# A change to a kernel

A Trainium2 kernel in raw Bass. Each change is traced through the code before it is run; then its result is given, and at the end why.

## The inputs

From the reference program:

~~~python
kernel_name = 'mk_xattn_ffn_d2_seqx_r8_12bbb5'
~~~

The reference program's inputs, by name, type and shape:

~~~text
x: float32 [4, 512, 128]
ctx_1024: float32 [4, 32, 128]
L0_xattn_ln_m_g: float32 [128]
L0_xattn_ln_m_b: float32 [128]
L0_xattn_ln_l_g: float32 [128]
L0_xattn_ln_l_b: float32 [128]
L0_xattn_Wq: float32 [128, 1024]
L0_xattn_Wkv: float32 [128, 2048]
L0_xattn_Wout: float32 [1024, 128]
L0_ffn_router_w: float32 [128, 8]
L0_ffn_router_b: float32 [8]
L0_ffn_w1: float32 [8, 128, 1024]
L0_ffn_w2: float32 [8, 512, 128]
L1_xattn_w_q: float32 [128, 128]
L1_xattn_w_kv: float32 [128, 16]
L1_xattn_w_concat: float32 [128, 128]
L1_ffn_Wr: float32 [128, 8]
L1_ffn_Wg: float32 [8, 128, 256]
L1_ffn_Wu: float32 [8, 128, 256]
L1_ffn_Wd: float32 [8, 256, 128]
~~~

## The kernel

This version passes the check below. Parts that the changes do not touch are left out, as marked.

~~~python
from contextlib import ExitStack
import concourse.bass as bass
from concourse import mybir
F32 = mybir.dt.float32
F32R = mybir.dt.float32r
I32 = mybir.dt.int32
U32 = mybir.dt.uint32
ALU = mybir.AluOpType
ACT = mybir.ActivationFunctionType
AX = mybir.AxisListType
P = 128
BANK = 512
EPS = 1e-5
class Steps:
    def __init__(self, sem, names):
        self.sem, self.names = sem, names
    def at(self, run, name):
        return self.sem, run * len(self.names) + self.names.index(name) + 1
def rounds(background, order, steps, lanes):
    for _ in range(steps):
        for job in background[:lanes]:
            try:
                name = next(job)
            except StopIteration:
                background.remove(job)
                continue
            if name is not None:
                order.append(name)
def build(nc, x, ctx, lnm_g, lnm_b, lnl_g, lnl_b, Wq, Wkv, Wout, rw, rb, w1, w2, cq, ckv, cc, Wr, Wg, Wu, Wd, out):
    B, S, D = x.shape
    M = ctx.shape[1]
    INNER = Wq.shape[1]
    DH = 64
    H = INNER // DH
    E = rw.shape[1]
    F_B = w2.shape[1]
    F_D = Wd.shape[1]
    HC = 16
    DC = D // HC
    TPB = S // P
    NT = B * TPB
    KT = S // P
    TOPS_OF = TPB + 1
    PAIRS = H // 2
    N = B * S
    ROW = D + 2
    TILES_B = (N - E) // P + E
    TILES_D = (2 * N - E) // P + E
    KNOWN = [(B - 1, B), (2, 3, B)]
    FIRST = [(0, *(-(-((w + 1) * k * S - E * (P - 1)) // P) - w for k in KNOWN[w][:-1])) for w in range(2)]
    EARLY = [FIRST[0][1], FIRST[1][1]]
    LAG = (1, 2)
    GROUP = 4
    RING = 12
    OTS = GROUP + 2
    ALL = B * PAIRS
    assert D == P and B * M == P and S == BANK and HC * M == BANK
    with ExitStack() as stack:
        def sb(name, *shape, dt=F32):
            return stack.enter_context(nc.sbuf_tensor(name, [P, *shape], dt))
        def sem(name):
            return stack.enter_context(nc.semaphore(name))
        X = sb("X", NT, D)
        NRM = sb("NRM", TPB, ROW)
        WC = sb("WC", 4, D)
        WKREP = WC[:, 3, :]
        CTX, CTXN, CT = (WC[:, i, :] for i in range(3))
        STATS = sb("STATS", B, TPB, 6)
        MV = sb("MV", B, TPB, 2)
        RSTD = sb("RSTD", B, TPB)
        NMR = sb("NMR", B, TPB)
        MINUS_HALF = sb("MINUS_HALF", TPB)
        IDENT = sb("IDENT", P)
        ONES = sb("ONES", P)
        GAINS = sb("GAINS", 4)
        GROWS = WC[0:4, 3, :]
        XT = sb("XT", S)
        CTH = sb("CTH", P, dt=F32R)
        CTL = sb("CTL", P, dt=F32R)
        CTRAW = sb("CTRAW", P)
        WOUT = sb("WOUT", PAIRS, D)
        KCH = sb("KCH", PAIRS, P, dt=F32R)
        KCF = sb("KCF", PAIRS, P)
        TOPS = sb("TOPS", TPB, 2, 2)
        TOPT = sb("TOPT", P)
        OWN_TILE = sb("OWN_TILE", TPB)
        MINUS = sb("MINUS", P, dt=F32R)
        with ExitStack() as queries:
            QF = queries.enter_context(nc.sbuf_tensor("QF", [P, GROUP, S], F32))
            TOPROW = queries.enter_context(nc.sbuf_tensor("TOPROW", [P, GROUP, S], F32R))
        BIG = sb("BIG", 3, KT * INNER)
        V = BIG[:, 1:3, :].rearrange("p k (t n) -> p k t n", t=KT)
        VC = sb("VC", B, PAIRS // GROUP, P)
        PT = sb("PT", 4, KT, S)
        PTT = PT[:, :, :, :].rearrange("p a k n -> p (a k n)").rearrange("p (r t h n) -> p r t h n", r=2, t=KT, h=2)
        PTC = sb("PTC", 2, 2, S)
        WA = PT[:, 0:2, :, :].rearrange("p a k n -> p (a k n)")[:, 0:3 * INNER]
        PSUMS = sb("PSUMS", 2, 2, S)
        ROWS_F = sb("ROWS_F", GROUP + 1, 32)
        REC = sb("REC", S)
        RECS = sb("RECS", S, dt=F32R)
        SPREAD_F = PT[:, 2, 0, :].rearrange("p (a n) -> p a n", a=GROUP)
        MINUS_F = PT[:, 2, 1, 0:P]
        SPREAD = sb("SPREAD", GROUP, P, dt=F32R)
        OT = sb("OT", OTS, S)
        RW = sb("RW", 2, E)
        RB = sb("RB", E)
        RBT = RB[:, :].unsqueeze(1).broadcast_to([P, TPB, E])
        TIE = sb("TIE", TPB, E)
        ROUT = sb("ROUT", 2, 6, TPB, E)
        RSM = sb("RSM", 2, 8, TPB)
        PLACE = sb("PLACE", 2, 3, TPB, E)
        SLOT = sb("SLOT", 2, 2, TPB, dt=I32)
        RUN = sb("RUN", 2, NT + 1, E)
        LOWER = sb("LOWER", P)
        TOKEN = sb("TOKEN", 2 * NT)
        EMPTY = sb("EMPTY", ROW)
        LIST_ROWS = [E * N + TILES_B * P, E * N + TILES_D * P]
        NUMBERS = [sb(f"NUMBERS_{w}", LIST_ROWS[i] // P, dt=I32)[:, :] for i, w in enumerate("bd")]
        LIN = sb("LIN", E * NT)
        INCL = sb("INCL", E, E)
        TAB = sb("TAB", 4, E)
        ROW_OF = sb("ROW_OF", TILES_D, dt=I32)
        DONE = sb("DONE", E)
        NEXT = sb("NEXT", E)
        LINB = sb("LINB", TILES_D)
        W_OF = sb("W_OF", TILES_D, dt=I32)
        KREP = PT[:, 1, 0, 0:P]
        VREP = sb("VREP", B, DC)
        with ExitStack() as first:
            def sb1(name, *shape):
                return first.enter_context(nc.sbuf_tensor(name, [P, *shape], F32R))
            WH = sb1("WH", 3, INNER)
            WL = sb1("WL", 3, INNER)
            XTH = sb1("XTH", 2, S)
            XTL = sb1("XTL", 2, S)
            QH = sb1("QH", 2, S)
            QL = sb1("QL", 2, S)
            KH = sb1("KH", 2, S)
            KL = sb1("KL", 2, S)
        W2ALL = sb("W2ALL", E * F_B)
        SIL = sb("SIL", 3, BANK)
        XGT = sb("XGT", 3, P)
        XG = sb("XG", RING, ROW)
        PASSED = sb("PASSED", TILES_D, E)
        SHIFT = sb("SHIFT", TILES_D, E)
        HAS = sb("HAS", E, NT)
        TAB8 = sb("TAB8", E, E)
        LINROW = sb("LINROW", 2, TILES_D)
        WS = sb("WS", 4, BANK)
        YS = sb("YS", 8, P)
        CMASK = sb("CMASK", HC)
        CMASK4 = sb("CMASK4", 4)
        CTREP = PT[:, 0, 2, :].rearrange("p (b c k) -> p b c k", b=B, c=4)
        C_BUFS = PTC[:, :, :, :].rearrange("p a b n -> p (a b n)")
        KBD = C_BUFS[:, 0:B * P].rearrange("p (b h k) -> p b h k", b=B, h=4)
        TOPC = C_BUFS[:, BANK:2 * BANK].rearrange("p (t c n) -> p t c n", t=TPB, c=4)
        TOPROWC = C_BUFS[:, 2 * BANK:3 * BANK]
        MINUSC = C_BUFS[:, 3 * BANK:3 * BANK + P]
        VBD = C_BUFS[:, 3 * BANK + P:3 * BANK + P + B * 32].rearrange("p (b n) -> p b n", b=B)
        SUMBD = C_BUFS[:, 3 * BANK + P + B * 32:3 * BANK + P + (B + 1) * 32]
        PSUM = stack.enter_context(nc.psum_tensor("PSUM", [P, 8, BANK], F32))
        W1G, W1U = BIG[:, 0, :], BIG[:, 1, :]
        WGUALL = BIG[:, 0, :]
        WDALL = BIG[:, 1, 0:E * 2 * F_D]
        INTS = [PSUMS[:, 0, i, 0:E * NT].bitcast(I32) for i in range(2)]
        TOKEN_INTS = PSUMS[:, 0, 0, E * NT:E * NT + NT].bitcast(I32)
        NORMS = [BIG[:, 2, i * TPB * ROW:(i + 1) * TPB * ROW] for i in range(2 * B - 1)]
        NORM = [NORMS[b].rearrange("p (t n) -> p t n", t=TPB) for b in range(B)]
        NORM2 = [NORMS[B + b].rearrange("p (t n) -> p t n", t=TPB) for b in range(B - 1)] + [NRM[:, :, :]]
        FEAT = [OT[:, b, :] for b in range(B)]
        QT = [NORMS[b][:, 0:S] for b in range(B)]
        OC = PSUMS[:, :, 0, :]
        def dram(name, rows, width):
            return nc.dram_tensor(name, [rows, width], F32, kind="Internal").ap()
        LIST = [dram("lists_b", E * N + TILES_B * P, ROW), dram("lists_d", E * N + TILES_D * P, ROW)]
        RES = [dram("results_b", N + LIST_ROWS[0], D), dram("results_d", 2 * N + LIST_ROWS[1], D)]
# ... lines 178 to 190 left out
        CONST = Steps(sem("consts"), ["ident0", "ident", "half", "ones", "empty", "numbers", "topt", "minus0", "rows0", "spread0",
# ... lines 192 to 199 left out
        RUN_OF = {name: i for i, name in enumerate(runs)}
        LN = Steps(sem("ln"), ["stats", "aggr"])
        LNP = Steps(sem("ln_pool"), ["eps", "less", "rstd", "bias"])
        s_nrm = sem("normed")
        LNB = [Steps(sem(f"ln_{b}"), ["stats", "aggr"]) for b in range(B)]
        LNBP = [Steps(sem(f"ln_pool_{b}"), ["eps", "less", "rstd", "bias"]) for b in range(B)]
# ... lines 206 to 210 left out
        TURN_OF = {name: i + 1 for i, name in enumerate(turns)}
        s_tr = sem("lane_turned")
        CTD = Steps(sem("ctx_dve"), ["ct", "low", "raw"])
        s_cth = sem("ctx_high")
        XTD = Steps(sem("features_dve"), ["feat", "low"])
# ... lines 216 to 218 left out
        s_spread = sem("spread")
        s_kc, s_kch, s_kcf = sem("context_keys"), sem("context_keys_high"), sem("context_keys_kept")
        s_vctx, s_vc = sem("v_ctx"), sem("v_ctx_kept")
        s_vp, s_v = sem("values"), sem("values_kept")
        s_qk, s_qkh, s_qkl = sem("queries_keys"), sem("qk_high"), sem("qk_low")
        s_top, s_max, s_comb = sem("top_scores"), sem("half_max"), sem("row_max")
        s_topt, s_toprow = sem("max_turned"), sem("max_rows")
        s_sc, s_exp = sem("scores"), sem("exps")
        s_ps = sem("key_tiles_added")
        s_pv, s_ot = sem("pv"), sem("ot_kept")
# ... lines 229 to 242 left out
        TABLES = Steps(sem("tables"), ["has", "used", "mul", "shift", "incl", "incl2", "passed", "moved", "row", "row_of",
                                       "exp", "w_of"])
        EARLY_TABLES = Steps(sem("early_tables"), ["has", "used", "mul", "shift", "incl", "incl2", "passed", "moved", "row",
                                                   "row_of", "exp", "w_of", "done", "next", "base"])
        MID_TABLES = Steps(sem("mid_tables"), EARLY_TABLES.names)
# ... lines 248 to 252 left out
        CMASKS = Steps(sem("masks"), ["one", "from", "head", "topc", "minus0", "minus1", "minus2", "minus3", "minus4"])
        CD = Steps(sem("kv_dve"), ["wk", "ctrep", "krep", "vrep", "mask4"])
        CP = Steps(sem("kv_pe"), ["k", "v"])
        s_kb, s_vb = sem("kb"), sem("vb")
        s_taken = [sem("taken_b"), sem("taken_d")]
        CPP = [Steps(sem(f"c_pe{b}"), ["turn", "q", "top", "topturn", "scores", "sums", "pv", "made"]) for b in range(B)]
        CPA = [Steps(sem(f"c_act{b}"), ["feat", "q", "toprow", "exp0", "exp1"]) for b in range(B)]
        CPD = [Steps(sem(f"c_dve{b}"), ["top0", "top1", "rec", "normed"]) for b in range(B)]
        s_cadd = sem("c_added")
        TAKES_BANKS = {"values", "context_values", "qk", "top", "max_turn", "scores", "context_scores", "context_sums", "spread", "out", "a_turn", "r0_turn", "r0_logits", "r0_run"}
        ITERATION = (
            "E A B PC CA0 C CA1 O0 ADD CS V qk p0 p1 t0 s0 t1 p2 t2 D s1 t3 p3 t4 P0 P2 s2 s3 rows mt O1 OUT "
            "O2 O3").split()
        beside = [{} for _ in range(ALL + 1)]
        def put(i, at, name, a):
            beside[i].setdefault(at, []).append((name, a))
        for g in range(2 * B):
            put(GROUP * g + GROUP - 1, "CS", "context_scores", g)
# ... lines 271 to 302 left out
                put(i + 6, "B", "r0_logits", b - 1)
                put(i + 6, "C", "r0_top", b - 1)
                put(i + 7, "A", "r0_hot", b - 1)
                put(i + 7, "D", "r0_run", b - 1)
        first_top = [("top", (0, c)) for c in range(TOPS_OF)]
        order = [("qk", 0), ("context_keys", 1)] + first_top[0:2] + [("values", (0, 0))] + first_top[2:4] + [("values", (0, 1))]
        order += first_top[4:] + [("max_turn", 0), ("context_kept", 1), ("counters", 0)]
        instead = [[("values", (0, 2))], [], [("values", (0, 3))], [("context_values", 0), ("spread_rounded", 0)]]
        for i in range(ALL):
            for at in ITERATION:
                if at[0] == "s":
                    order.append(("scores", (i, int(at[1]))))
                elif at in ("qk", "mt") and i + 1 < ALL:
                    order.append(("qk" if at == "qk" else "max_turn", i + 1))
                elif at[0] == "t" and i + 1 < ALL:
                    order.append(("top", (i + 1, int(at[1]))))
                elif at[0] == "p":
                    order += [("pv", (i - 1, int(at[1])))] if i else instead[int(at[1])]
                elif at == "rows" and i and i % 2 == 0:
                    order.append(("rows", i - 1))
                else:
                    order += beside[i].get(at, [])
        last = 2 * B - 1
        for at in ITERATION:
# ... lines 327 to 340 left out
        order_a, place, out_at, sums_at = [], 0, {}, {}
# ... lines 342 to 355 left out
        SCORED = {step: i + 1 for i, step in enumerate(scored)}
        def scores_of(i):
            return SCORED["scores", (i, KT - 1)]
        def context_of(g):
            return SCORED["context_scores", g]
        order_c = [(step.rstrip("0123"), int(step[-1])) for step in (
# ... lines 362 to 368 left out
        def rows_done(which, b):
            return s_sent[which][b % 2], 16 * TPB * (which + 1) * (b // 2 + 1)
        def over_e(v):
            return v.unsqueeze(2).broadcast_to([P, TPB, E])
        def stage(which):
            FF, tiles = (F_B, TILES_B) if which == 0 else (F_D, TILES_D)
            return FF, tiles, 0 if which == 0 else TILES_B
        HIDT = WS
        def tables_of(which, j):
            level = FIRST[which].index(j)
            steps = (EARLY_TABLES, MID_TABLES)[level] if level < len(FIRST[which]) - 1 else TABLES
            return steps, which if steps is not MID_TABLES else 0
        def table_made(which, j, name):
            steps, run = tables_of(which, j)
            return steps.at(run, name)
        def tile_banks(which, j):
            if which == 0:
                return (3 if j == 1 else 7, (2, 0)[j % 2], (6, 5)[j % 2]) if j < EARLY[0] else (6 + j % 2, (2, 0)[j % 2], 4 + j % 2)
            return (6, 5)[j] if j < 2 else 7, j % 3, (6, 3)[j % 2], 4 + j % 2
        def fetched(g):
            return s_x[g % 8], 16 * (g // 8 + 1)
        def scattered(g):
            return s_y[g % 8], 16 * (g // 8 + 1)
# ... lines 392 to 430 left out
            def gates_of(first, end):
                sp.dma_start(W1G.rearrange("p (e n) -> p e n", e=E)[:, first:end, :],
                             w1[first:end, :, 0:F_B].rearrange("e p n -> p e n")).then_inc(ld_w1, 16)
# ... lines 434 to 547 left out
            def send(which, b, rows, parts):
                for k, t in parts:
                    pool.indirect_dma_start(
                        LIST[which], bass.IndirectOffsetOnAxis(ap=SLOT[:, b % 2, k, t:t + 1].bitcast(U32), axis=0),
                        rows[k][:, t, :], None).then_inc(s_sent[which][b % 2], 16)
            def scatter(which, j):
                g = stage(which)[2] + j
                pool.wait_ge(s_ysc, g + 1)
                pool.indirect_dma_start(
                    RES[which], bass.IndirectOffsetOnAxis(ap=XG[:, g % RING, D:D + 1].bitcast(U32), axis=0),
                    YS[:, g % 8, :], None).then_inc(s_y[g % 8], 16)
# ... lines 559 to 627 left out
        def scalar_program(act):
            def normalise(run, j, src, dst, n, made=LNP, normed=s_nrm):
                act.wait_ge(*made.at(run, "bias"))
                for t in range(n):
                    last = act.activation(dst(t), src(t), ACT.Identity, scale=RSTD[:, j, t:t + 1], bias=NMR[:, j, t:t + 1])
                last.then_inc(normed, 1)
            def x_of(b):
                return lambda t: X[:, b * TPB + t, :]
            def nrm(t):
                return NRM[:, t, 0:D]
            normalise(RUN_OF["ctx"], 1, lambda t: CTX, lambda t: CTXN, 1)
            def round_weights(w, ld):
                act.wait_ge(ld, 16)
                act.activation(WH[:, w, :], WA[:, w * INNER:(w + 1) * INNER], ACT.Copy).then_inc(s_wh, 1)
            def round_context_keys(part):
                act.wait_ge(s_kc, part + 1)
                act.activation(KCH[:, part * GROUP:(part + 1) * GROUP, :].rearrange("p n m -> p (n m)"), PSUM[:, 7 - part, :],
                               ACT.Copy).then_inc(s_kch, 1)
            def keep_weights(j):
                if j in (0, EARLY[0]):
                    act.wait_ge(*(TABLES if j else EARLY_TABLES).at(0, "w_of"))
                if j == 0:
                    act.wait_ge(ld_w1, 48)
                if j >= 2:
                    act.wait_ge(s_gu, j - 1)
                at = act.value_load(W_OF[0:1, j:j + 1], min_val=0, max_val=(E - 1) * BANK)
                act.activation(WS[:, 2 * (j % 2):2 * (j % 2) + 2, :], BIG[:, 0:2, bass.ds(at, BANK)], ACT.Copy).then_inc(s_ws, 1)
            def silu(which, j):
                FF, n_tiles, before = stage(which)
                g = before + j
                act.wait_ge(s_gu, g + 1)
                if which == 0 and j >= 3 or which == 1 and j < 3:
                    act.wait_ge(s_dn, g - 2)
                act.activation(SIL[:, g % 3, 0:FF], PSUM[:, tile_banks(which, j)[1], 0:FF], ACT.Silu).then_inc(s_sil, 1)
            def keep_hidden(j):
                g = TILES_B + j
                act.wait_ge(s_th, j + 1)
                act.activation(HIDT[:, j % 4, 0:F_D], PSUM[:, tile_banks(1, j)[3], 0:F_D], ACT.Copy).then_inc(s_ht, 1)
            def experts(which, first):
                n_tiles = stage(which)[1]
                if which == 0:
                    keep_weights(first)
                    keep_weights(first + 1)
                for j in range(first, n_tiles + which):
                    if j < n_tiles:
                        silu(which, j)
                    if which == 0 and j + 2 < n_tiles:
                        keep_weights(j + 2)
                    if which == 1 and j > first:
                        keep_hidden(j - 1)
            round_weights(1, ld_wk)
            act.wait_ge(*CTD.at(0, "ct"))
            act.activation(CTH[:, :], CT, ACT.Copy).then_inc(s_cth, 1)
            round_weights(0, ld_wq)
            normalise(RUN_OF["a", 0], 0, x_of(0), nrm, TPB)
            def split_features(b):
                k = b % 2
                act.wait_ge(*XTD.at(b, "feat"))
                if b >= 2:
                    act.wait_ge(s_qk, (b - 1) * PAIRS)
                    act.wait_ge(s_vp, (b - 1) * KT)
                act.activation(XTH[:, k, :], XT[:, :], ACT.Copy).then_inc(s_xth, 1)
            round_context_keys(0)
            split_features(0)
            round_weights(2, ld_wv)
            act.wait_ge(*CONST.at(0, "minus2"))
            act.activation(MINUS[:, :], MINUS_F, ACT.Copy).then_inc(s_const_r, 1)
            for name, a, place, banks in order_a:
                if name == "values":
# ... lines 697 to 700 left out
                    act.activation(V[:, b % 2, kt, :].rearrange("p (a n) -> p a n", a=2), PSUM[:, place:place + 2, :],
                                   ACT.Copy).then_inc(s_v, 1)
                elif name == "context_values":
                    act.wait_ge(s_vctx, 1)
                    act.activation(VC[:, :, :, :].rearrange("p (a b) g n -> p a (b g n)", a=2), PSUM[:, place:place + 2, :],
                                   ACT.Copy).then_inc(s_vc, 1)
                elif name == "context_keys":
                    round_context_keys(a)
                elif name == "spread_rounded":
                    act.wait_ge(*CONST.at(0, "spread"))
                    act.activation(SPREAD[:, :, :], SPREAD_F, ACT.Copy).then_inc(s_const_r, 1)
                elif name == "qk":
                    act.wait_ge(s_qk, a + 1)
                    if a >= 2:
                        act.wait_ge(s_sc, scores_of(a - 2))
                    act.activation(QH[:, a % 2, :], PSUM[:, place, :], ACT.Copy).then_inc(s_qkh, 1)
                    act.activation(KH[:, a % 2, :], PSUM[:, place + 1, :], ACT.Copy).then_inc(s_qkh, 1)
                    if a >= GROUP:
                        act.wait_ge(s_sc, context_of(a // GROUP - 1))
                    act.activation(QF[:, a % GROUP, :], PSUM[:, place, :], ACT.Copy).then_inc(s_qkh, 1)
                elif name == "max_turn":
                    act.wait_ge(s_topt, a + 1)
                    if a >= GROUP:
                        act.wait_ge(s_sc, context_of(a // GROUP - 1))
                    if a == 0:
                        act.wait_ge(*CONST.at(0, "own"))
                    for t in range(TPB):
                        last = act.activation(TOPROW[:, a % GROUP, t * P:(t + 1) * P], PSUM[:, place, 0:P], ACT.Copy,
                                              scale=OWN_TILE[:, t:t + 1])
                    last.then_inc(s_toprow, 1)
                elif name == "scores":
                    i, kt = a
                    act.wait_ge(s_sc, SCORED[name, a])
                    if i >= 2 and kt == 0:
                        act.wait_ge(s_pv, i - 1)
                        act.wait_ge(s_ps, 3 * (i - 1))
                    if i < 2 and kt == 0:
                        act.wait_ge(s_wl, 3)
                    if i == 1 and kt == 0:
                        act.wait_ge(s_const_r, 2)
                    act.activation(PTT[:, i % 2, kt], PSUM[:, place:place + 2, :], ACT.Exp, scale=DH ** -0.5).then_inc(s_exp, 1)
                elif name == "context_scores":
                    act.wait_ge(s_sc, context_of(a))
                    if a >= 2:
                        act.wait_ge(s_bc, 4 * (a - 2) + 2)
                        act.wait_ge(s_rows, GROUP // 2 * (a - 1))
                    act.activation(PTC[:, a % 2], PSUM[:, place:place + 2, :], ACT.Exp, scale=DH ** -0.5).then_inc(s_exp, 1)
                elif name == "pv" and a[1] == KT - 1:
                    i = a[0]
                    act.wait_ge(s_pv, i + 1)
                    if i >= OTS:
                        act.wait_ge(s_out, (i - OTS) // GROUP + 1)
                    act.activation(OT[:, i % OTS, :], PSUM[:, 6, :], ACT.Copy).then_inc(s_ot, 1)
                elif name == "one_over" and a[1] == 0:
                    g = a[0]
                    act.wait_ge(s_rows, GROUP // 2 * (g + 1))
                    if g:
                        act.wait_ge(s_recl, g)
                    act.activation(REC[0:64, :], PSUM[0:64, 7, :], ACT.Copy).then_inc(s_half, 1)
                elif name == "one_over" and a[1] == 3:
                    g = a[0]
                    act.wait_ge(s_rec, 4 * (g + 1))
                    if g:
                        act.wait_ge(s_bc, 4 * g)
                    act.activation(RECS[0:64, :], REC[0:64, :], ACT.Copy).then_inc(s_rech, 1)
                elif name == "a_split":
                    split_features(a)
# ... lines 768 to 785 left out
            for name, a in order_c:
                if name == "c_norm":
                    normalise(0, a, x_of(a), lambda t: NORM[a][:, t, 0:D], TPB, LNBP[a], s_nrmb[a])
                elif name == "c_feat":
                    act.wait_ge(*CPP[a].at(0, "turn"))
                    act.activation(FEAT[a], PSUM[:, 6, :], ACT.Copy).then_inc(CPA[a].sem, 1)
                elif name == "c_q":
                    act.wait_ge(*CPP[a].at(0, "q"))
                    act.activation(QT[a], PSUM[:, 6, :], ACT.Copy).then_inc(CPA[a].sem, 1)
                elif name == "c_topturn":
                    act.wait_ge(*CPP[a].at(0, "topturn"))
                    if a:
                        act.wait_ge(*CPP[a - 1].at(0, "scores"))
                    act.activation(TOPROWC, PSUM[:, 6, :], ACT.Copy).then_inc(CPA[a].sem, 1)
                elif name == "c_scores":
                    act.wait_ge(*CPP[a].at(0, "scores"))
                    if a >= 2:
                        act.wait_ge(*CPP[a - 2].at(0, "pv"))
                    for k in range(2):
                        act.activation(PT[:, 2 + a % 2, 2 * k:2 * k + 2, :], PSUM[:, 2 * k:2 * k + 2, :], ACT.Exp,
                                       scale=DC ** -0.5).then_inc(CPA[a].sem, 1)
                elif name == "r_norm":
                    normalise(1, a, x_of(a), lambda t: NORM[a][:, t, 0:D], TPB, LNBP[a], s_nrmb[a])
                elif name == "r_turn":
                    act.wait_ge(*RP1[a].at(0, "turn"))
                    act.activation(FEAT[a], PSUM[:, 7, :], ACT.Copy).then_inc(RA1[a].sem, 1)
                    act.wait_ge(s_nrmb[a], 2)
                    act.activation(NORM2[a][:, :, 0:D], NORM[a][:, :, 0:D], ACT.Copy)
                    act.wait_ge(s_jp, 1)
                    act.activation(NORM[a][:, :, D].bitcast(I32), TOKEN[:, a * TPB:(a + 1) * TPB], ACT.Copy)
                    act.activation(NORM2[a][:, :, D].bitcast(I32), TOKEN[:, NT + a * TPB:NT + (a + 1) * TPB], ACT.Copy).then_inc(s_copied, 1)
                elif name == "r_rest":
                    act.wait_ge(*RD1[a].at(0, "diff"))
                    act.activation(RSM[:, a % 2, 3], RSM[:, a % 2, 2], ACT.Exp).then_inc(RA1[a].sem, 1)
            experts(1, 0)
        def vector_program(dve):
            def x_of(b):
                return lambda t: X[:, b * TPB + t, :]
            def features(b, bank):
                dve.wait_ge(s_tr, TURN_OF["a", b])
                dve.wait_ge(s_gk, 1)
                if b > 0:
                    dve.wait_ge(s_xth, b)
                    dve.wait_ge(*XTD.at(b - 1, "low"))
                if b > 2:
                    dve.wait_ge(*RP0.at(b - 3, "logits"))
                dve.tensor_scalar(XT[:, :], PSUM[:, bank, :], GAINS[:, 0:1], GAINS[:, 1:2], ALU.mult, ALU.add).then_inc(XTD.sem, 1)
            def split_features(b):
                k = b % 2
                dve.wait_ge(s_xth, b + 1)
                dve.wait_ge(*XTD.at(b, "feat"))
                dve.tensor_tensor(XTL[:, k, :], XT[:, :], XTH[:, k, :].bitcast(F32), ALU.subtract).then_inc(XTD.sem, 1)
            def mean_and_variance(run, j, src, n, lane=LN, normed=s_nrm):
                if run:
                    dve.wait_ge(normed, run)
                for t in range(n):
                    last = dve.bn_stats(STATS[:, j, t, :], src(t))
                last.then_inc(lane.sem, 1)
                dve.wait_ge(*lane.at(run, "stats"))
                for t in range(n):
                    last = dve.bn_aggr(MV[:, j, t, :], STATS[:, j, t, :])
                last.then_inc(lane.sem, 1)
# ... lines 848 to 853 left out
            def rest_of_weights(w, nth):
                dve.wait_ge(s_wh, nth)
                dve.tensor_tensor(WL[:, w, :], WA[:, w * INNER:(w + 1) * INNER], WH[:, w, :].bitcast(F32), ALU.subtract).then_inc(s_wl, 1)
            def keep_context_keys(part):
                dve.wait_ge(s_kch, part + 1)
                dve.tensor_copy(KCF[:, part * GROUP:(part + 1) * GROUP, :].rearrange("p n m -> p (n m)"),
                                PSUM[:, 7 - part, :]).then_inc(s_kcf, 1)
# ... lines 861 to 892 left out
                def after(name):
                    dve.wait_ge(*steps.at(run, name))
                def tell(i):
                    i.then_inc(steps.sem, 1)
# ... lines 897 to 962 left out
            def add_to_x(b, bank, made, added, before):
                xb = X[:, b * TPB:(b + 1) * TPB, :]
                dve.wait_ge(*made)
                if before:
                    dve.wait_ge(*before)
                dve.tensor_tensor(xb, xb, PSUM[:, bank, :].rearrange("p (t n) -> p t n", t=TPB), ALU.add).then_inc(added, 1)
# ... lines 969 to 979 left out
                def after(name):
                    dve.wait_ge(*steps.at(run, name))
                def tell(i):
                    i.then_inc(steps.sem, 1)
# ... lines 984 to 1044 left out
            TABLE_PARTS = ("used", "shift", "passed", "moved", "rows", "columns")
            LATER_PARTS = [(1, part) for part in (*TABLE_PARTS, "base")] + [(2, part) for part in TABLE_PARTS]
            def keep_x(which, j):
                g = stage(which)[2] + j
                dve.wait_ge(s_tx, g + 1)
                if g >= 3 and (which == 0 or j < 3):
                    dve.wait_ge(s_gu, g - 2)
                dve.tensor_copy(XGT[:, g % 3, :], PSUM[:, tile_banks(which, j)[0], 0:P]).then_inc(s_xt, 1)
            def gated(which, j):
                FF, n_tiles, before = stage(which)
                bank = tile_banks(which, j)[1]
                up = PSUM[:, bank + 1, :] if FF == BANK else PSUM[:, bank, FF:2 * FF]
                sl = SIL[:, (before + j) % 3, 0:FF]
                dve.wait_ge(s_sil, before + j + 1)
                dve.tensor_tensor(sl, sl, up, ALU.mult).then_inc(s_hid, 1)
            def scaled(which, j):
                g = stage(which)[2] + j
                dve.wait_ge(s_dn, g + 1)
                if g >= 8:
                    dve.wait_ge(*scattered(g - 8))
                dve.tensor_scalar(YS[:, g % 8, :], PSUM[:, tile_banks(which, j)[2], 0:D], XG[:, g % RING, D + 1:D + 2], None,
                                  ALU.mult).then_inc(s_ysc, 1)
            def experts(which, first):
                n_tiles = stage(which)[1]
# ... lines 1069 to 1079 left out
            for name, a, place, banks in order_a:
# ... lines 1081 to 1099 left out
                    if c < TPB:
                        dve.tensor_reduce(TOPS[:, c, 0, :], PSUM[:, place:place + 2, :], AX.X, ALU.max).then_inc(s_max, 1)
                    else:
                        dve.tensor_reduce(TOPS[:, :, 1, :].rearrange("p t h -> p h t"),
                                          PSUM[:, place:place + 2, 0:TPB * M].rearrange("p h (t n) -> p h t n", t=TPB),
                                          AX.X, ALU.max).then_inc(s_max, 1)
                elif name == "max_turn":
                    dve.wait_ge(s_max, TOPS_OF * (a + 1))
                    if a:
                        dve.wait_ge(s_topt, a)
                    else:
                        dve.wait_ge(*CONST.at(0, "topt"))
                    dve.tensor_reduce(TOPT[:, :].rearrange("p (h n) -> p n h", h=2)[:, 0:TPB, :],
                                      TOPS[:, :, :, :].rearrange("p t a h -> p t h a"), AX.X, ALU.max).then_inc(s_comb, 1)
                elif name == "one_over":
                    g, c = a
                    cols = slice(c * P, (c + 1) * P)
                    if c == 0:
                        dve.wait_ge(s_half, g + 1)
                        dve.tensor_tensor(REC[0:64, :], REC[0:64, :], PSUM[64:128, 7, :], ALU.add).then_inc(s_sums, 1)
                        dve.wait_ge(s_sums, g + 1)
# ... lines 1121 to 1127 left out
                elif name == "spread":
                    dve.wait_ge(s_bc, 4 * (a // GROUP) + 3 + a % GROUP // 2)
                    dve.wait_ge(s_on, 4 * (a // GROUP) + 2)
                    ot = OT[:, a % OTS:a % OTS + 2, :]
                    dve.tensor_tensor(ot, ot, PSUM[:, place:place + 2, :], ALU.mult).then_inc(s_on, 1)
                elif name == "context_add":
                    g, half = a
                    pair = GROUP * g + 2 * half
                    dve.wait_ge(s_bc, 4 * g + half + 1)
                    dve.wait_ge(s_ot, pair + 2)
                    ot = OT[:, pair % OTS:pair % OTS + 2, :]
                    dve.tensor_tensor(ot, ot, PSUM[:, sums_at[a]:sums_at[a] + 2, :], ALU.add).then_inc(s_on, 1)
# ... lines 1140 to 1171 left out
                elif name == "kv_copies":
                    dve.wait_ge(ld_c, 48)
                    dve.tensor_copy(WKREP.rearrange("p (h d) -> p h d", h=HC),
                                    WC[:, 2, 0:DC].unsqueeze(1).broadcast_to([P, HC, DC])).then_inc(CD.sem, 1)
                    dve.wait_ge(s_pv, ALL - 1)
                    dve.wait_ge(s_ps, 3 * (ALL - 1))
                    dve.wait_ge(*CTD.at(0, "raw"))
                    dve.tensor_copy(CTREP[:, :, :, :], CTRAW[:, :].rearrange("p (b k) -> p b k", b=B).unsqueeze(2).broadcast_to(
# ... lines 1180 to 1187 left out
            def take_back(which, k, b):
                xb = X[:, b * TPB:(b + 1) * TPB, :]
                dve.wait_ge(s_back[k][b], 32 if which == 1 and k == 0 else 16)
                if k:
                    dve.wait_ge(s_taken[which], b + 1)
                else:
                    dve.wait_ge(*((s_add, 2 * (b + 1)) if which == 0 else (s_cadd, b + 1)))
                dve.tensor_tensor(xb, xb, PT[:, 2 * k, b, :].rearrange("p (t n) -> p t n", t=TPB), ALU.add).then_inc(s_taken[which], 1)
            for name, a in order_c:
# ... lines 1197 to 1200 left out
                elif name == "c_top":
                    dve.wait_ge(*CPP[a].at(0, "top"))
                    if a:
                        dve.wait_ge(*CPP[a - 1].at(0, "topturn"))
# ... lines 1205 to 1239 left out
        def tensor_program(pe):
            free = {i: None for i in range(8)}
            def claim(*banks):
                for bank in banks:
                    if free[bank]:
                        pe.wait_ge(*free[bank])
            def release(banks, by):
                for bank in banks:
                    free[bank] = by
            def turned(bank, src, n, done):
                claim(bank)
                for t in range(n):
                    last = pe.transpose(PSUM[:, bank, t * P:(t + 1) * P], src(t), IDENT[:, :])
                last.then_inc(done, 1)
            def three(dst, aH, aL, bH, bL):
                pe.matmul(dst, aH, bH, start=True, stop=False)
                pe.matmul(dst, aH, bL, start=False, stop=False)
                return pe.matmul(dst, aL, bH, start=False, stop=True)
            def keep_busy(bank, n):
                claim(bank)
                for _ in range(n):
                    pe.matmul(PSUM[:, bank, :], MINUS[:, :], SPREAD[:, :, :], start=True, stop=True)
            column = [{}, {}]
            def read_column(which, j):
                column[which][j] = pe.value_load(W_OF[0:1, j:j + 1], min_val=0, max_val=(E - 1) * BANK)
            def turn_x(which, j):
                g = stage(which)[2] + j
                bank = tile_banks(which, j)[0]
                pe.wait_ge(*fetched(g))
                claim(bank)
                if j in FIRST[which]:
                    pe.wait_ge(*table_made(which, j, "w_of"))
                    read_column(which, j)
                pe.transpose(PSUM[:, bank, 0:P], XG[:, g % RING, 0:D], IDENT[:, :]).then_inc(s_tx, 1)
                free[bank] = s_xt, g + 1
# ... lines 1275 to 1297 left out
            def turn_h(j):
                g = TILES_B + j
                bank = tile_banks(1, j)[3]
                pe.wait_ge(s_hid, g + 1)
                if j < 2:
                    claim(bank)
                for f in range(F_D // P):
                    last = pe.transpose(PSUM[:, bank, f * P:(f + 1) * P], SIL[:, g % 3, f * P:(f + 1) * P], IDENT[:, :])
                last.then_inc(s_th, 1)
                free[bank] = s_ht, j + 1
# ... lines 1308 to 1336 left out
            pe.wait_ge(ld_g, 64)
            pe.transpose(PSUM[:, 4, 0:4], GROWS, IDENT[0:4, 0:4]).then_inc(s_gt, 1)
            free[4] = s_gk, 1
            pe.wait_ge(s_nrm, RUN_OF["ctx"] + 1)
# ... lines 1341 to 1345 left out
            def turn_nrm(run, bank, free_by):
                pe.wait_ge(s_nrm, run + 1)
                turned(bank, lambda t: NRM[:, t, 0:D], TPB, s_tr)
                free[bank] = free_by
            def context_keys(part):
                claim(7 - part)
                for pr in range(part * GROUP, (part + 1) * GROUP):
                    c = slice(pr * P, (pr + 1) * P)
                    last = three(PSUM[:, 7 - part, pr % GROUP * P:(pr % GROUP + 1) * P], WH[:, 1, c], WL[:, 1, c], CTH[:, :], CTL[:, :])
                last.then_inc(s_kc, 1)
                free[7 - part] = s_kcf, part + 1
# ... lines 1357 to 1361 left out
            for name, a, place, banks in order_a:
# ... lines 1363 to 1417 left out
                                last = pe.matmul(PSUM[:, place + h, t * M:(t + 1) * M], QH[r, i % 2, t * P:(t + 1) * P],
                                                 KCH[r, pr, b * M:(b + 1) * M], start=True, stop=True)
                    last.then_inc(s_top, 1)
                    release(mine, (s_max, TOPS_OF * i + c + 1))
                elif name == "max_turn":
                    pe.wait_ge(s_comb, a + 1)
                    pe.transpose(PSUM[:, place, 0:P], TOPT[:, :], IDENT[:, :]).then_inc(s_topt, 1)
                    release(mine, (s_toprow, a + 1))
                elif name == "scores":
                    i, kt = a
                    k, pr = i % 2, i % PAIRS
                    if kt == 0:
                        pe.wait_ge(s_qkl, 2 * i + 2)
                        if i == 0:
                            pe.wait_ge(s_const_r, 1)
                    for step in range(4):
                        if (kt, step) == (0, 3):
                            pe.wait_ge(s_toprow, i + 1)
                        for h in range(2):
                            r = slice(DH * h, DH * h + DH)
# ... lines 1438 to 1440 left out
                            last = pe.matmul(PSUM[:, place + h, :], lhs, rhs, start=step == 0, stop=step == 3)
                    last.then_inc(s_sc, 1)
                    release(mine, (s_exp, SCORED[name, a]))
                elif name == "context_scores":
# ... lines 1445 to 1449 left out
                    for step in range(2):
                        if step:
                            pe.wait_ge(s_toprow, GROUP * (a + 1))
                        for p in range(GROUP):
                            for h in range(2):
# ... lines 1455 to 1457 left out
                                last = pe.matmul(PSUM[p * M:(p + 1) * M, place + h, :], lhs, rhs, start=step == 0, stop=step == 1)
                    last.then_inc(s_sc, 1)
                    release(mine, (s_exp, context_of(a)))
                elif name == "pv":
                    i, kt = a
                    b, pr = divmod(i, PAIRS)
                    if kt == 0:
                        pe.wait_ge(s_exp, scores_of(i))
                        pe.wait_ge(s_v, (b + 1) * KT)
                        if i:
                            free[6] = s_ot, i
                        claim(6)
                    for h in range(2):
                        cols = slice((2 * pr + h) * DH, (2 * pr + h + 1) * DH)
                        last = pe.matmul(PSUM[DH * h:DH * h + DH, 6, :], V[:, b % 2, kt, cols], PTT[:, i % 2, kt, h, :],
                                         start=kt == 0, stop=kt == KT - 1)
                    if kt == KT - 1:
                        last.then_inc(s_pv, 1)
                        free[6] = s_ot, i + 1
                elif name == "context_sums":
                    g, half = a
                    b = g // 2
                    if half == 0:
                        pe.wait_ge(s_exp, context_of(g))
                    if g == 0:
                        pe.wait_ge(s_vc, 1)
# ... lines 1484 to 1491 left out
                elif name == "rows":
                    g, p = divmod(a, GROUP)
                    pe.wait_ge(s_ps, 3 * (a + 1) if a < ALL - 1 else 3 * a + 1)
                    if p == 1:
                        claim(7)
# ... lines 1497 to 1501 left out
                    if p == GROUP - 1:
                        pe.wait_ge(s_exp, context_of(g))
                        for h in range(2):
                            last = pe.matmul(PSUM[32 * h:32 * h + 32, 7, :], ROWS_F[:, GROUP, :], PTC[:, g % 2, h, :],
# ... lines 1506 to 1657 left out
            def _(eng):
                sync_program(eng)
            @block.gpsimd
            def _(eng):
                pool_program(eng)
            @block.scalar
            def _(eng):
                scalar_program(eng)
            @block.vector
            def _(eng):
                vector_program(eng)
            @block.tensor
            def _(eng):
                tensor_program(eng)
_INS = ['x', 'ctx_1024', 'L0_xattn_ln_m_g', 'L0_xattn_ln_m_b', 'L0_xattn_ln_l_g', 'L0_xattn_ln_l_b', 'L0_xattn_Wq',
        'L0_xattn_Wkv', 'L0_xattn_Wout', 'L0_ffn_router_w', 'L0_ffn_router_b', 'L0_ffn_w1', 'L0_ffn_w2', 'L1_xattn_w_q',
        'L1_xattn_w_kv', 'L1_xattn_w_concat', 'L1_ffn_Wr', 'L1_ffn_Wg', 'L1_ffn_Wu', 'L1_ffn_Wd']
def kernel(**inputs):
# ... lines 1676 to 1681 left out
    for name in _INS:
        a = _np.ascontiguousarray(inputs[name])
        arrays[f"in_{name}"] = a
        args.append(nc.dram_tensor(f"in_{name}", a.shape, _mybir.dt.from_np(a.dtype), kind="ExternalInput").ap())
    shape = _np.shape(inputs["x"])
    args.append(nc.dram_tensor("out_x", shape, _mybir.dt.float32, kind="ExternalOutput").ap())
# ... lines 1688 to 1690 left out
~~~

## The check

Each version is built for the chip and then run in the instruction-level simulator with its race detector on. The run must end, and the outputs must be finite and agree with the reference within bounds. A version can fail by a data race, a semaphore race, a deadlock, NaN or inf, wrong values, a read of memory that it has not written, or a refusal by the build. The simulator fills memory that was never written with NaN and refuses most reads of bytes that still belong to an earlier tile.

## Change 1, to the kernel above

~~~diff
--- before.py
+++ after.py
@@ -259,9 +259,9 @@
         CPA = [Steps(sem(f"c_act{b}"), ["feat", "q", "toprow", "exp0", "exp1"]) for b in range(B)]
         CPD = [Steps(sem(f"c_dve{b}"), ["top0", "top1", "rec", "normed"]) for b in range(B)]
         s_cadd = sem("c_added")
-        TAKES_BANKS = {"values", "context_values", "qk", "top", "max_turn", "scores", "context_scores", "context_sums", "spread", "out", "a_turn", "r0_turn", "r0_logits", "r0_run"}
+        TAKES_BANKS = {"values", "context_values", "qk", "top", "scores", "context_scores", "context_sums", "spread", "out", "a_turn", "r0_turn", "r0_logits", "r0_run"}
         ITERATION = (
-            "E A B PC CA0 C CA1 O0 ADD CS V qk p0 p1 t0 s0 t1 p2 t2 D s1 t3 p3 t4 P0 P2 s2 s3 rows mt O1 OUT "
+            "E A B PC CA0 C CA1 O0 ADD CS V qk p0 p1 t0 s0 t1 p2 t2 D s1 t3 p3 t4 rm P0 P2 s2 s3 rows mt O1 OUT "
             "O2 O3").split()
         beside = [{} for _ in range(ALL + 1)]
         def put(i, at, name, a):
@@ -306,14 +306,14 @@
                 put(i + 7, "D", "r0_run", b - 1)
         first_top = [("top", (0, c)) for c in range(TOPS_OF)]
         order = [("qk", 0), ("context_keys", 1)] + first_top[0:2] + [("values", (0, 0))] + first_top[2:4] + [("values", (0, 1))]
-        order += first_top[4:] + [("max_turn", 0), ("context_kept", 1), ("counters", 0)]
+        order += first_top[4:] + [("row_max", 0), ("context_kept", 1), ("max_turn", 0), ("counters", 0)]
         instead = [[("values", (0, 2))], [], [("values", (0, 3))], [("context_values", 0), ("spread_rounded", 0)]]
         for i in range(ALL):
             for at in ITERATION:
                 if at[0] == "s":
                     order.append(("scores", (i, int(at[1]))))
-                elif at in ("qk", "mt") and i + 1 < ALL:
-                    order.append(("qk" if at == "qk" else "max_turn", i + 1))
+                elif at in ("qk", "rm", "mt") and i + 1 < ALL:
+                    order.append(({"qk": "qk", "rm": "row_max", "mt": "max_turn"}[at], i + 1))
                 elif at[0] == "t" and i + 1 < ALL:
                     order.append(("top", (i + 1, int(at[1]))))
                 elif at[0] == "p":
@@ -718,16 +718,6 @@
                     if a >= GROUP:
                         act.wait_ge(s_sc, context_of(a // GROUP - 1))
                     act.activation(QF[:, a % GROUP, :], PSUM[:, place, :], ACT.Copy).then_inc(s_qkh, 1)
-                elif name == "max_turn":
-                    act.wait_ge(s_topt, a + 1)
-                    if a >= GROUP:
-                        act.wait_ge(s_sc, context_of(a // GROUP - 1))
-                    if a == 0:
-                        act.wait_ge(*CONST.at(0, "own"))
-                    for t in range(TPB):
-                        last = act.activation(TOPROW[:, a % GROUP, t * P:(t + 1) * P], PSUM[:, place, 0:P], ACT.Copy,
-                                              scale=OWN_TILE[:, t:t + 1])
-                    last.then_inc(s_toprow, 1)
                 elif name == "scores":
                     i, kt = a
                     act.wait_ge(s_sc, SCORED[name, a])
@@ -1103,7 +1093,7 @@
                         dve.tensor_reduce(TOPS[:, :, 1, :].rearrange("p t h -> p h t"),
                                           PSUM[:, place:place + 2, 0:TPB * M].rearrange("p h (t n) -> p h t n", t=TPB),
                                           AX.X, ALU.max).then_inc(s_max, 1)
-                elif name == "max_turn":
+                elif name == "row_max":
                     dve.wait_ge(s_max, TOPS_OF * (a + 1))
                     if a:
                         dve.wait_ge(s_topt, a)
@@ -1111,6 +1101,15 @@
                         dve.wait_ge(*CONST.at(0, "topt"))
                     dve.tensor_reduce(TOPT[:, :].rearrange("p (h n) -> p n h", h=2)[:, 0:TPB, :],
                                       TOPS[:, :, :, :].rearrange("p t a h -> p t h a"), AX.X, ALU.max).then_inc(s_comb, 1)
+                elif name == "max_turn":
+                    dve.wait_ge(s_topt, a + 1)
+                    if a == 0:
+                        dve.wait_ge(*CONST.at(0, "own"))
+                    if a >= GROUP:
+                        dve.wait_ge(s_sc, context_of(a // GROUP - 1))
+                    dve.tensor_tensor(TOPROW[:, a % GROUP, :].rearrange("p (t n) -> p t n", t=TPB),
+                                      PSUM[:, 6, 0:P].unsqueeze(1).broadcast_to([P, TPB, P]),
+                                      OWN_TILE[:, :].unsqueeze(2).broadcast_to([P, TPB, P]), ALU.mult).then_inc(s_toprow, 1)
                 elif name == "one_over":
                     g, c = a
                     cols = slice(c * P, (c + 1) * P)
@@ -1421,8 +1420,9 @@
                     release(mine, (s_max, TOPS_OF * i + c + 1))
                 elif name == "max_turn":
                     pe.wait_ge(s_comb, a + 1)
-                    pe.transpose(PSUM[:, place, 0:P], TOPT[:, :], IDENT[:, :]).then_inc(s_topt, 1)
-                    release(mine, (s_toprow, a + 1))
+                    claim(6)
+                    pe.transpose(PSUM[:, 6, 0:P], TOPT[:, :], IDENT[:, :]).then_inc(s_topt, 1)
+                    free[6] = s_toprow, a + 1
                 elif name == "scores":
                     i, kt = a
                     k, pr = i % 2, i % PAIRS
@@ -1464,8 +1464,6 @@
                     if kt == 0:
                         pe.wait_ge(s_exp, scores_of(i))
                         pe.wait_ge(s_v, (b + 1) * KT)
-                        if i:
-                            free[6] = s_ot, i
                         claim(6)
                     for h in range(2):
                         cols = slice((2 * pr + h) * DH, (2 * pr + h + 1) * DH)
~~~

### Trace

1. Hunks in diff order.
 - `TAKES_BANKS` loses "max_turn". `ITERATION` gains "rm" after t4.
 - The prologue order becomes row_max 0, context_kept 1, max_turn 0, counters 0. The loop emits `("row_max", i + 1)` at "rm".
 - ACT loses the four copies into TOPROW and their waits on s_topt, s_sc and CONST "own".
 - DVE: the TOPT reduction is renamed row_max. A new max_turn does one `tensor_tensor` from PSUM bank 6 and OWN_TILE into TOPROW, incrementing s_toprow.
 - PE: the max_turn transpose goes to bank 6, with `claim(6)` and `free[6] = s_toprow, a + 1`.
 - PE pv: `if i: free[6] = s_ot, i` is removed.

2. Bank 6, first trips. `context_keys(1)` writes bank 7 - 1 = 6 and leaves `free[7 - part] = s_kcf, part + 1`, that is s_kcf 2. Max_turn 0 on PE then waits s_comb 1 and s_kcf 2. Could that block, since DVE supplies both? DVE runs row_max 0 (s_comb 1), then context_kept 1, and only then max_turn 0 with its wait on s_topt 1. `keep_context_keys` waits on `s_kch, part + 1`, which ACT gives at its earlier context_keys item. The body of the context_kept branch is left out; its name and the helper point to s_kcf 2. The new placement of context_kept before max_turn avoids the cycle.

3. Bank 6 in the loop. At i = 0 there is no pv; max_turn 1 claims s_toprow 1 and sets s_toprow 2. At i = 1, pv(0, 0) claims s_toprow 2, so DVE has read the transpose before a matmul overwrites it. After pv(0, 3), `free[6] = s_ot, i + 1` is s_ot 1, and max_turn 2 claims it, so ACT's copy into OT precedes the transpose. At i = 6, pv(5, 0) claims s_toprow 7, pv(5, 3) sets s_ot 6, and max_turn 7 claims 6 and sets s_toprow 8. All of p0 to p3 precede mt in ITERATION, so no transpose lands within an open pv accumulation.

4. Is the removed override missed? It would now replace the s_toprow entry by an s_ot entry and so lose the read by DVE; without it each claim sees the last true user. At i = ALL - 1 no max_turn is emitted, because `i + 1 < ALL` fails; "rm" falls to `beside[i].get`, which is empty. The final pv(ALL - 1) claims s_ot ALL - 1 from pv(ALL - 2, 3), as the old override would have set. The tail order is partly left out.

5. PSUM state. The Trainium skill's PSUM page says that engines sharing a bank and quadrant must be kept apart, and that a start matmul clears the bits of the bank on the quadrants it writes. The pv matmuls use `start=kt == 0`, one group per head on partitions 0-63 and 64-127, so separate quadrants. An fp32 transpose that left bits set is cleared by pv's first matmul. ACT, DVE and PE take bank 6 in turn through s_pv/s_ot and s_topt/s_toprow. No overlap is found.

6. Operand legality. In `tensor_tensor`, in0 is `PSUM[:, 6, 0:P]` broadcast to [P, 4, 128], in1 is OWN_TILE [P, 4] broadcast to the same, and out is TOPROW's 512 columns viewed [P, 4, 128]. Only one input is in PSUM, as the skill page requires. The output is F32R in SBUF, like XTL's existing subtract on DVE. Values are turned × OWN_TILE[:, t], exactly the old Copy with scale. The transpose fills all 128 × 128 words read, and TOPT's unused columns come from CONST "topt", still awaited in row_max 0.

7. TOPROW reuse. Slot a % 4 is rewritten after `s_sc, context_of(a // GROUP - 1)`, kept on DVE. Take a = 7, slot 3: context_scores 0 comes at CS of i = 3, before scores(3, kt). Can DVE overwrite row 3 while scores(3) reads it? DVE also waits s_topt 8, incremented by the transpose issued at i = 6 after scores(3) to scores(6); the TensorE page says matmuls complete in program order, and a transpose is a matmul. That closes it. Readers wait `s_toprow, i + 1` in scores and `GROUP * (a + 1)` in context_scores; at g = 0 that is 4, supplied by max_turn 3 at i = 2.

8. TOPT and TOPS. Row_max i + 1 waits `s_max, TOPS_OF * (a + 1)`: for a = 1 that is 10 of 5 per pair, all issued by t4, just before rm. It waits s_topt a, so the previous transpose has read TOPT. PE waits s_comb a + 1 before reading. Later tops overwrite TOPS; their guards are left out, but the reduction now stands earlier, never later, so the distance to the next top only grows.

9. Removed ACT waits. Does some later ACT write lean on them? QH/KH wait on scores_of(a - 2), QF on context_of, PTT on s_pv and s_ps, OT on s_out, PTC on s_bc and s_rows. Each prints its own guard. The CONST "own" wait went with the only ACT read of OWN_TILE, and DVE has it at a = 0. SPREAD_F and MINUS_F have their own CONST waits. s_toprow is now raised by DVE alone, once per a, so no second source meets its waits.

10. PE leaning on s_toprow as evidence of ACT progress: could context_scores have needed it for QF? At CS of i = 3 the last scores wait was s_toprow 3, and QF row 3 is written at the qk of i = 2, before max_turn 3; the old value 3 did not cover it, so a separate wait must exist among the omitted lines.

11. Deadlock. DVE at mt waits for PE's transpose, which follows s2, s3 and rows; rows need s_ps and bank 7, whose producers are earlier items. ACT's pv copy at p3 also precedes mt. At a = 4 context_of(0) is queued at CS of the same iteration, before mt. So every printed wait points back in the one order all engines walk. In the rotation, removing a taker postpones or leaves unchanged the reuse of banks by other rotated items. The allocation loop is left out.

12. No fault emerges. The riskiest new access is the transpose into bank 6 between pv groups; `claim(6)` with s_ot before it and `free[6] = s_toprow, a + 1` after it close both sides. The remaining doubt is the omitted allocation and tail. The forecast is a pass.

Verdict before the run: it passes the check (chance of passing: 87 in 100).

### Result

The version passed the check. It also gave the right result on a Trainium2 chip.

## Why change 1 passed

A near version deadlocked:

~~~text
DeadlockException: Deadlock detected!
simulate(): machine quiescent with 11 timeline(s) still parked — deadlock:
  Core 0: DVE waits for PE, PE waits for DVE.
  Core 0: DVE is stuck at I-3660 (EventSemaphore, just before kernel.py:1110): max_turned (Sem189) is 0 and must be >= 1. PE I-5897 (Matmult, kernel.py:1424) would add 1, but PE is stuck at it; 31 more instructions would add to it.
  Core 0: PE is stuck at I-5897 (Matmult, kernel.py:1424): context_keys_kept (Sem178) is 1 and must be >= 2. DVE I-3663 (TensorCopy, kernel.py:849) would add 1, but comes 2 instructions after I-3660, where DVE is stuck.
[cut]
~~~

From that version to this one:

~~~diff
--- before.py
+++ after.py
@@ -307,5 +307,5 @@
         first_top = [("top", (0, c)) for c in range(TOPS_OF)]
         order = [("qk", 0), ("context_keys", 1)] + first_top[0:2] + [("values", (0, 0))] + first_top[2:4] + [("values", (0, 1))]
-        order += first_top[4:] + [("row_max", 0), ("max_turn", 0), ("context_kept", 1), ("counters", 0)]
+        order += first_top[4:] + [("row_max", 0), ("context_kept", 1), ("max_turn", 0), ("counters", 0)]
         instead = [[("values", (0, 2))], [], [("values", (0, 3))], [("context_values", 0), ("spread_rounded", 0)]]
         for i in range(ALL):
~~~

The easiest place to break it is the prologue. `context_keys(1)` fills bank 7 - 1 = 6 and leaves `free[7 - part] = s_kcf, part + 1`, so `claim(6)` before transpose 0 waits for s_kcf 2. DVE alone raises s_kcf, in the `tensor_copy` of `keep_context_keys`. DVE's new max_turn opens with `dve.wait_ge(s_topt, a + 1)`, that is, with a wait for that transpose. The copy must therefore stand ahead of the wait in DVE's program, which `("row_max", 0), ("context_kept", 1), ("max_turn", 0)` gives.

The near version swaps the last two. Its message shows both sides. DVE is stuck at I-3660 on max_turned (s_topt), 0 and not 1. PE is stuck at I-5897 on context_keys_kept (s_kcf), 1 and not 2. The missing increment is I-3663, a TensorCopy behind I-3660 on DVE. The rule comes from the code's waits and the message: an engine parked at a wait does not reach its own later increment.

In the kernel before the change, DVE's max_turn 0 only reduced and did not wait for transpose 0 (max_turn 1 was the first to wait on `s_topt`), and the transpose went to a rotated `place`. In the loop, `free[6] = s_toprow, a + 1` and `free[6] = s_ot, i + 1` make the transposes and pv alternate on bank 6.

The trace in hindsight. The forecast was right. Step 2 decided it: it named s_kcf 2, asked whether DVE and PE could block each other, and found that context_kept before max_turn "avoids the cycle". The near version's message confirms that cycle and the omitted context_kept body's link to s_kcf. Steps 3 and 7 recount correctly (s_toprow 2, 7 and 8; s_ot 1 and 6; s_topt 8). Step 8 on the guards of TOPS, step 10's "a separate wait must exist", and step 11's claims about s_ps and about banks in the rotation rested on left-out lines or a guess, as did step 4's tail. The pass shows no fault from these in this version, without showing the omitted lines.

To carry over. When a step moves to another engine and gains a wait, and its bank becomes a fixed one, find the last user of that bank before the first trip. If the waiting engine itself makes the increment releasing it, as DVE does with s_kcf here, check that this increment precedes the new wait in that engine's own program.
